# A change to a kernel

A Trainium2 kernel in raw Bass. Each change is traced through the code before it is run; then its result is given, and at the end why.

## The inputs

From the reference program:

~~~python
kernel_name = 'mk_recurrent_d2_jaxref_r4_5c9c62'
~~~

The reference program's inputs, by name, type and shape:

~~~text
L0_attn_x: float32 [8, 512, 256]
L0_attn_W_in: float32 [256, 64]
L0_attn_b_in: float32 [64]
L0_attn_W_gate: float32 [256, 256]
L0_attn_b_gate: float32 [256]
L0_attn_A: float32 [64, 64]
L0_attn_Bm: float32 [64, 64]
L0_attn_C: float32 [256, 64]
L0_attn_D: float32 [256, 64]
L0_attn_W_out: float32 [256, 256]
L0_attn_b_out: float32 [256]
L0_ffn_wf: float32 [256, 256]
L0_ffn_uf: float32 [256, 256]
L0_ffn_bf: float32 [256]
L0_ffn_wi: float32 [256, 256]
L0_ffn_ui: float32 [256, 256]
L0_ffn_bi: float32 [256]
L0_ffn_wc: float32 [256, 256]
L0_ffn_uc: float32 [256, 256]
L0_ffn_bc: float32 [256]
L0_ffn_wo: float32 [256, 256]
L0_ffn_uo: float32 [256, 256]
L0_ffn_bo: float32 [256]
L0_ffn_in_c: float32 [256]
L1_attn_W_key: float32 [256, 256]
L1_attn_W_query: float32 [256, 256]
L1_attn_W_value: float32 [256, 256]
L1_attn_W_proj: float32 [256, 256]
L1_ffn_prototypes: float32 [32, 256]
L1_ffn_B: float32 [32, 16, 256]
L1_ffn_A: float32 [32, 256, 16]
L1_ffn_bias: float32 [32, 256]
L1_ffn_temp: float32 []
~~~

## The kernel

This version passes the check below. Parts that the changes do not touch are left out, as marked.

~~~python
from contextlib import ExitStack
import concourse.bass as bass
from concourse import mybir
F32 = mybir.dt.float32
BF16 = mybir.dt.bfloat16
U32 = mybir.dt.uint32
ALU = mybir.AluOpType
ACT = mybir.ActivationFunctionType
AX = mybir.AxisListType
B, T, D = 8, 512, 256
ST = 64
P = 128
KT = D // P
NT = T // P
H, HD = 16, 16
NP, RANK = 32, 16
NR = NP * RANK
HALF = T // 2
HT = NT // 2
STEPS = T // B // 2
EPS = 1e-5
SPLIT = 3
PAIRS = [(0, 0), (0, 1), (0, 2), (1, 0), (1, 1), (2, 0)]
BLOCKS = [(0, 3), (3, 2), (5, 1)]
KS = len(PAIRS) * HD
# ... lines 26 to 30 left out
G = 4
GH = H // G
# ... lines 33 to 40 left out
LEAD = 6
# ... lines 42 to 45 left out
        self.sem, self.per, self.step, self.credit = handle, per, step, credit
    def at(self, it, n):
        return it * (self.per * self.step) + (n * self.step + self.credit)
def two_layers(nc, a, out):
    ctx = ExitStack()
    with ctx:
        def sb(name, shape, dt=F32):
            return ctx.enter_context(nc.sbuf_tensor(name, shape, dt))
        def sem(name):
            return ctx.enter_context(nc.semaphore(name))
# ... lines 56 to 65 left out
        HU = sb("HU", [P, B, T])
        w_cd = sb("w_cd", [P, D])
        w_out = sb("w_out", [P, KT, D])
        w_qk = sb("w_qk", [P, 2, KT, D])
# ... lines 70 to 75 left out
        ident = sb("ident", [P, P])
# ... lines 77 to 80 left out
        mhalf = sb("mhalf", [P, NT])
        eps = sb("eps", [P, NT])
        iota = sb("iota", [P, NP])
        ones = sb("ones", [P, P])
        p2 = sb("p2", [P, NP])
        ntemp = sb("ntemp", [P, 1])
        atemp = sb("atemp", [P, 1])
        bout = sb("bout", [P, D])
        UC = sb("UC", [P, NT, D])
# ... lines 90 to 92 left out
        XT = sb("XT", [P, KT, T])
        GT = sb("GT", [P, KT, T])
        WX = sb("WX", [P, NT, D])
        X1 = sb("X1", [P, NT, D])
        XNB = sb("XNB", [P, NT, D])
        YS = sb("YS", [P, KT, T])
        SG = sb("SG", [P, NT, D])
        S1 = sb("S1", [P, NT, D])
        XT1 = sb("XT1", [P, KT, T])
        QF = sb("QF", [P, 2 * KT, T])
        QB = sb("QB", [P, SPLIT, 2 * KT, T], BF16)
        OS = sb("OS", [P, T])
# ... lines 105 to 107 left out
        stb = sb("stb", [P, 2 * NT])
        amv = sb("amv", [P, B, HT, 2])
        abn = sb("abn", [P, B, HT, 6])
        minus = sb("minus", [P, NT])
        bnst = sb("bnst", [P, NT, 6])
        mv = sb("mv", [P, NT, 2])
        rst = sb("rst", [P, NT])
        mrs = sb("mrs", [P, NT])
        half1 = sb("half1", [P, 1])
        x2 = sb("x2", [P, NT])
# ... lines 118 to 130 left out
        AT = sb("AT", [P, NT, D])
# ... lines 132 to 153 left out
        w_uo = part(KT, D)
# ... lines 155 to 157 left out
        XB = part(2, KT, HALF)
        CT = part(KT, T)
# ... lines 160 to 168 left out
        ptsq = SG2[:, 0, 0:KT * NP].rearrange("p (a b) -> p a b", b=NP)
# ... lines 170 to 173 left out
        VA = part(NT, H, 32)
        R1 = YS[:, :, :].rearrange("p a b -> p (a b)").rearrange("p (t o) -> p t o", t=NT)
        bo = OS[:, 0:D]
        HMS = (HM, QF[:, 3, :])
        AO = QF[:, 0:KT, :]
        PS = ctx.enter_context(nc.psum_tensor("PS", [P, 8, 512], F32))
        ld_in = sem("ld_in")
        ld_w = sem("ld_w")
        ld_b = sem("ld_b")
        const = sem("const")
        init = sem("init")
# ... lines 185 to 204 left out
        b_xt = count("b_xt", 2)
        b_u = count("b_u", 2)
        b_ue = count("b_ue", 2)
        b_sx = [dcount(f"b_sx{e}", 1) for e in range(2)]
        a_ss = sem("a_ss")
        c_x = [dcount(f"c_x{n}", 1) for n in range(2)]
        c_u = [count(f"c_u{n}", 1) for n in range(2)]
# ... lines 212 to 216 left out
        c_c = count("c_c", 2 * 4, 5)
        c_hs = [count(f"c_hs{n}", n + 1) for n in range(2)]
        c_gs = dcount("c_gs", 2)
# ... lines 220 to 225 stand in the diff
        f_act = sem("f_act")
        f_set = sem("f_set")
        l_xt, l_gt, l_wx, l_x, l_st = (dcount(n, 1) for n in ("l_xt", "l_gt", "l_wx", "l_x", "l_st"))
        x_n = count("x_n", NT)
        y_mm = count("y_mm", KT)
        y_v = count("y_v", KT)
        y_p = count("y_p", 2)
        g_h = count("g_h", 1)
        p_xn = count("p_xn", 1)
        p_hq = count("p_hq", 1)
        g_t = count("g_t", 3)
        p_sg = count("p_sg", 1)
        s_mm = count("s_mm", 2)
        s_v = count("s_v", 2)
        s_p = count("s_p", 2)
        n_st = count("n_st", 2 * NT)
        n_rs = count("n_rs", 2)
        n_mr = count("n_mr", 2)
        n_xn = count("n_xn", NT)
        n_x2 = count("n_x2", NT)
        n_tr = count("n_tr", KT)
        n_xt = count("n_xt", KT)
        q_mm = count("q_mm", 4)
        q_e = count("q_e", 4)
        q_r = count("q_r", 4)
        q_1 = count("q_1", 2)
        q_2 = count("q_2", 2)
# ... lines 253 to 268 left out
        m_ld = [dcount(f"m_ld{n}", 2) for n in range(G)]
# ... lines 270 to 306 left out
        loads_b = [
            (w_uo, rows(a["uoT"])), (w_cd[0:ST, :], a["CT"]), (w_cd[ST:P, :], a["DT"]),
            (w_out[:, :, :], rows(a["W_out"])),
            (QF[:, 0, :].rearrange("p (k n) -> p k n", k=KT), rows(a["WqT"])),
            (QF[:, 1, :].rearrange("p (k n) -> p k n", k=KT), rows(a["WkT"])), (w_v[:, :, :], rows(a["WvT"])),
            (w_pr[:, :, :], rows(a["WpT"])), (w_b[:, :, :], rows(a["BT"])), (w_a[:, :, :], rows(a["AT"])),
# ... lines 313 to 317 left out
        def _(sp):
# ... lines 319 to 323 left out
            def hold():
                sp.sem_inc(carried, 1)
# ... lines 326 to 362 left out
            def pair(it, late, more):
                at = it + late * (B // 2)
                for e in range(2):
                    if not late:
                        if more:
                            sp.wait_ge(b_xn.sem, b_xn.at(it, e + 1))
                            hold()
                            load_late(it + 1, e)
                        save_late(it, e)
                    save_half(it, e, late)
                    sp.wait_ge(c_z.sem, c_z.at(at, 5 * (e + 1)))
                    hold()
                    if more:
                        load_half(it + 1, e, late)
                    else:
                        load_half(0, e, 1)
            with sp.Fori(0, B // 2 - 1) as it:
                pair(it, 0, True)
            for e in range(2):
                sp.wait_ge(b_sx[e].sem, b_sx[e].at(B // 2 - 1, 0))
            pair(B // 2 - 1, 0, False)
            for e in range(2):
                sp.wait_ge(b_sx[e].sem, b_sx[e].at(B // 2, 0))
# ... lines 386 to 393 stand in the diff
                hold()
                sp.wait_ge(p_sg.sem, p_sg.at(b, 0))
                hold()
                sp.wait_ge(x_n.sem, x_n.at(b, 0))
                sp.dma_start(XT[:, :, :], xt_d[one].rearrange("o p k t -> p (o k) t")).then_inc(l_xt.sem, 16)
                sp.dma_start(GT[:, :, :], gt_d[one].rearrange("o p k t -> p (o k) t")).then_inc(l_gt.sem, 16)
                sp.dma_start(WX[:, :, :], wx_d[one].rearrange("o p j d -> p (o j) d")).then_inc(l_wx.sem, 16)
                sp.dma_start(stb[:, :], st_d[one].rearrange("o p c -> p (o c)")).then_inc(l_st.sem, 16)
            def load_rows(b):
                sp.wait_ge(x_sv.sem, x_sv.at(b, 0))
                hold()
# ... lines 405 to 464 left out
                    load_operands(b + 1, 2, True)
            sp.wait_ge(c_gs.sem, c_gs.at(B // 2 + 1, 0))
            sp.wait_ge(c_ws.sem, c_ws.at(B // 2 + 1, 0))
# ... lines 468 to 473 stand in the diff
            sp.wait_ge(c_ws.sem, 16 * (2 * B + 1))
            load_gates(1)
            save_x1(0)
            load_rows(1)
# ... lines 478 to 483 stand in the diff
                stage1(b, True, True)
                stage2(b, True)
                stage3(b, True)
# ... lines 487 to 496 left out
        def _(pool):
# ... lines 498 to 566 left out
            with pool.Fori(0, B // 2) as it:
                pool.wait_ge(c_u[1].sem, c_u[1].at(it, 1))
# ... lines 569 to 571 left out
                pool.wait_ge(c_hs[0].sem, c_hs[0].at(it, 1))
                late_deviations(it, 1)
                pool.wait_ge(b_sc.sem, b_sc.at(it, 2))
                pool.wait_ge(b_ue.sem, b_ue.at(it, 2))
# ... lines 576 to 594 stand in the diff
            def gate_states(b):
                pool.wait_ge(y_v.sem, y_v.at(b, KT))
                pool.wait_ge(g_h.sem, g_h.at(b, 1))
                g_.tensor_tensor(YS[:, :, :], YS[:, :, :], GT[:, :, :], ALU.mult).then_inc(y_p.sem, 1)
                pool.wait_ge(y_p.sem, y_p.at(b, 1))
                g_.tensor_tensor(YS[:, :, :], YS[:, :, :], XT[:, :, :], ALU.add).then_inc(y_p.sem, 1)
            def add_bias(b):
                pool.wait_ge(x_n.sem, x_n.at(b, NT))
                g_.tensor_tensor(XNB[:, :, :], XNB[:, :, :],
                                 bout[:, :].unsqueeze(1).to_broadcast([P, NT, D]), ALU.add
                                 ).then_inc(p_xn.sem, 1)
            def gate_hidden(b):
                pool.wait_ge(g_t.sem, g_t.at(b, 3))
                g_.tensor_tensor(SG[:, :, :], SG[:, :, :], WX[:, :, :], ALU.mult).then_inc(p_sg.sem, 1)
            def residual(b):
                pool.wait_ge(p_sg.sem, p_sg.at(b, 1))
                pool.wait_ge(s_v.sem, s_v.at(b, 2))
                g_.tensor_tensor(S1[:, :, :], S1[:, :, :], SG[:, :, :], ALU.mult).then_inc(s_p.sem, 1)
# ... lines 613 to 627 stand in the diff
                                 near[:, :, :].rearrange("p a b -> p (a b)"), halves[:, :], ALU.pow
                                 ).then_inc(d_p.sem, 1)
            def stage1(b, more, more2):
                if more2:
                    add_final(b + 2)
# ... lines 633 to 635 left out
            def stage3(b, more2):
                if more2:
                    gate_hidden(b + 2)
                    gate_states(b + 2)
                    add_bias(b + 2)
            def stage0(b, more):
# ... lines 642 to 653 stand in the diff
            gate_states(1)
            add_bias(1)
            stage0(0, True)
            with pool.Fori(0, B - 2) as b:
# ... lines 658 to 664 left out
        def _(pe):
# ... lines 666 to 670 left out
            def turn_rows(bank, rows_of, done):
                for k in range(KT):
                    for j in range(HT):
                        mm = pe.transpose(PS[:, bank, k * HALF + j * P:k * HALF + (j + 1) * P],
                                          rows_of[:, j, k * P:(k + 1) * P], ident[:, :])
                mm.then_inc(done, 1)
            def project_in(bank, turned_rows, done):
                for k in range(KT):
                    mm = pe.matmul(PS[ST:P, bank, 0:HALF], w_in[:, k], turned_rows[:, k], start=(k == 0),
                                   stop=(k == KT - 1))
                mm.then_inc(done, 1)
            for i in range(B + 1):
# ... lines 683 to 686 left out
                    turn_rows(i % 4, xnp[i % 4], a_tr)
                if i:
                    pe.wait_ge(a_xt, i)
# ... lines 690 to 701 stand in the diff
                pe.wait_ge(b_xn.sem, b_xn.at(it, e + 1))
                pe.wait_ge(b_xt.sem, b_xt.at(it, e))
                turn_rows(5, xnp[e], b_tr.sem)
            def late_project(it, e):
# ... lines 706 to 712 stand in the diff
                    for k in range(KT):
                        work.append((PS[:, z, m * HALF:(m + 1) * HALF], w_x[:, z, k, m * P:(m + 1) * P],
                                     XB[:, n, k], m == k == 0, False, None, z, m))
                for z, m in gates:
                    for k in range(KT):
                        work.append((PS[:, z, m * HALF:(m + 1) * HALF], w_c[:, z, k, m * P:(m + 1) * P],
                                     CT[:, k, late * HALF:(late + 1) * HALF], False, k == KT - 1,
                                     c_z if m == k == 1 else None, z, m))
                for m in range(KT):
                    for k in range(KT):
                        work.append((PS[:, 3, m * HALF:(m + 1) * HALF], w_gate[:, k, m * P:(m + 1) * P],
# ... lines 724 to 731 left out
                for s, (o, lhs, rhs, first, last, done, z, m) in enumerate(work):
# ... lines 733 to 743 left out
                    if s == len(gates) * KT:
                        pe.wait_ge(c_c.sem, c_c.at(b, 4 * n))
                    mm = pe.matmul(o, lhs, rhs, start=first, stop=last, skip_group_check=True)
                    if done:
                        mm.then_inc(done.sem, 1)
                    if not late and s == 14:
# ... lines 750 to 770 stand in the diff
                return PS[:, bank + j // 2, j % 2 * D:(j % 2 + 1) * D]
            def mix(b, m, after):
                if m == 0 and after:
                    pe.wait_ge(e_v.sem, e_v.at(b - 2, 2))
                hu = HU[:, bass.ds(b, 1), :].rearrange("p o t -> p (o t)")
                pe.matmul(PS[:, 6 + m, :], w_cd[:, m * P:(m + 1) * P], hu, start=True, stop=True
                          ).then_inc(y_mm.sem, 1)
            def leave(b, n):
                if n == 0:
                    pe.wait_ge(w_e.sem, w_e.at(b, 0))
                    pe.wait_ge(h_e.sem, h_e.at(b, 0))
                    pe.wait_ge(y_p.sem, y_p.at(b, 2))
                for j in (2 * n, 2 * n + 1):
                    for k in range(KT):
                        mm = pe.matmul(tokens(6, j), YS[:, k, j * P:(j + 1) * P], w_out[:, k],
                                       start=(k == 0), stop=(k == KT - 1))
                mm.then_inc(s_mm.sem, 1)
            def normal_turn(b):
                pe.wait_ge(v_e.sem, v_e.at(b - 1, 2))
                pe.wait_ge(n_xn.sem, n_xn.at(b, NT))
                for k in range(KT):
                    for j in range(NT):
                        mm = pe.transpose(PS[:, 6 + k, j * P:(j + 1) * P], S1[:, j, k * P:(k + 1) * P],
                                          ident[:, :])
                    mm.then_inc(n_tr.sem, 1)
            def query_key(b, n):
                if n == 0:
                    pe.wait_ge(n_xt.sem, n_xt.at(b, KT))
                elif n > 1:
                    pe.wait_ge(q_r.sem, q_r.at(b, n - 1))
                for k in range(KT):
                    mm = pe.matmul(PS[:, 6 + n % 2, :], w_qk[:, n // 2, k, n % 2 * P:(n % 2 + 1) * P],
                                   XT1[:, k], start=(k == 0), stop=(k == KT - 1))
                mm.then_inc(q_mm.sem, 1)
            def distance(b):
                pe.wait_ge(q_r.sem, q_r.at(b, 3))
                for j in range(NT):
                    for k in range(KT):
                        mm = pe.matmul(PS[:, 6, j * NP:(j + 1) * NP], XT1[:, k, j * P:(j + 1) * P],
# ... lines 810 to 990 left out
            def stage3(b, more, more2):
                side = {0: [lambda: values(b, 2)], 2: [lambda: values_turn(b, 2)]}
                if more2:
                    side[1] = [lambda: mix(b + 2, 0, True)]
                    side[2].append(lambda: mix(b + 2, 1, True))
# ... lines 996 to 998 left out
                        side.setdefault(4 + j, []).append(lambda j=j: low_rank_turn(b + 1, j, more2))
                    side[8] = [lambda: weights_turn(b + 1)]
                stage(b, 3, side, (b + 1, 0) if more else None)
# ... lines 1002 to 1018 stand in the diff
            pe.wait_ge(init, 8)
            pe.wait_ge(q_r.sem, q_r.at(0, 4))
            pe.wait_ge(d_v.sem, d_v.at(0, 1))
            for m in range(KT):
                mix(1, m, False)
# ... lines 1024 to 1027 left out
            pe.wait_ge(y_v.sem, y_v.at(1, 2))
# ... lines 1029 to 1050 left out
        def _(act):
            s_ = nc.scalar
# ... lines 1053 to 1056 left out
            for i in range(B + 1):
# ... lines 1058 to 1060 left out
                if i:
                    act.wait_ge(a_u, i)
                    s_.activation(HU[ST:P, i - 1, 0:HALF], PS[ST:P, 4 + (i - 1) % 2, 0:HALF], ACT.Identity,
                                  bias=b_in[ST:P, 0:1]).then_inc(a_ue, 1)
            act.wait_ge(ld_w, 16 * len(loads))
            s_.mul(b_z[:, 0:2], b_z[:, 0:2], 0.5).then_inc(act_init, 1)
            s_.mul(b_z[:, 3], b_z[:, 3], 0.5).then_inc(act_init, 1)
# ... lines 1068 to 1070 left out
            def take_turned(it, e):
                act.wait_ge(b_tr.sem, b_tr.at(it, e + 1))
                act.wait_ge(b_sx[e].sem, b_sx[e].at(it, 0))
                s_.copy(xtl[e], PS[:, 5, :].rearrange("p (k t) -> p k t", k=KT)).then_inc(b_xt.sem, 1)
            def take_inputs(it, e):
# ... lines 1076 to 1082 stand in the diff
                    nxt = (step + 1) % (2 * STEPS)
                    if s == 0:
                        act.wait_ge(c_hs[n].sem, c_hs[n].at(b, 0))
                    s_.activation(HB[0:ST, nxt], PS[0:ST, 7, 0:B], ACT.Tanh).then_inc(c_h.sem, 1)
                    if s in tasks:
                        z, m = tasks[s]
                        if m == 0:
                            act.wait_ge(c_z.sem, c_z.at(b, 5 * n + z + 1))
                            if z < 3:
                                act.wait_ge(c_c.sem, c_c.at(b, 4 * n))
                            else:
                                act.wait_ge(c_gs.sem, c_gs.at(b, n))
                        dst = TG[:, z, m] if z < 3 else GS[:, m]
                        s_.activation(dst, PS[:, z, m * HALF:(m + 1) * HALF], ACT.Tanh,
                                      bias=b_z[:, z, m:m + 1], scale=(1.0 if z == 2 else 0.5)
                                      ).then_inc(c_t.sem, 1)
                    if not late and s == 16:
# ... lines 1100 to 1110 stand in the diff
            def normal_again(b, half):
                if half == 0:
                    act.wait_ge(l_st.sem, l_st.at(b, 1))
                    act.wait_ge(l_x.sem, l_x.at(b, 1))
                    act.wait_ge(s_v.sem, s_v.at(b, 0))
                for j in (2 * half, 2 * half + 1):
                    s_.activation(XNB[:, j], X1[:, j], ACT.Identity, scale=stb[:, j:j + 1],
                                  bias=stb[:, NT + j:NT + j + 1]).then_inc(x_n.sem, 1)
            def hidden(b, n):
                if n == 0:
                    act.wait_ge(p_hq.sem, p_hq.at(b, 1))
                    s_.activation(WX[:, :, :], WX[:, :, :], ACT.Tanh).then_inc(g_t.sem, 1)
                elif n == 1:
                    act.wait_ge(g_t.sem, g_t.at(b, 1))
                    act.wait_ge(s_p.sem, s_p.at(b, 0))
                    act.wait_ge(n_x2.sem, n_x2.at(b, 0))
                    s_.activation(SG[:, :, :], WX[:, :, :], ACT.Tanh, scale=0.5).then_inc(g_t.sem, 1)
                else:
                    act.wait_ge(g_t.sem, g_t.at(b, 2))
                    s_.activation(SG[:, :, :], SG[:, :, :], ACT.Identity, scale=0.5, bias=half1[:, 0:1]
                                  ).then_inc(g_t.sem, 1)
            def open_gate(b):
                act.wait_ge(l_gt.sem, l_gt.at(b, 1))
                s_.activation(GT[:, :, :], GT[:, :, :], ACT.Identity, scale=0.5, bias=half1[:, 0:1]
                              ).then_inc(g_h.sem, 1)
            def normalise(b, upto):
                act.wait_ge(n_mr.sem, n_mr.at(b, 2))
                for j in range(upto):
                    s_.activation(S1[:, j], X1[:, j], ACT.Identity, scale=rst[:, j:j + 1],
                                  bias=mrs[:, j:j + 1]).then_inc(n_xn.sem, 1)
# ... lines 1141 to 1155 left out
            def take_normal(b, upto):
                act.wait_ge(v_mm.sem, v_mm.at(b, 0))
                for k in range(upto):
                    act.wait_ge(n_tr.sem, n_tr.at(b, k + 1))
                    s_.copy(XT1[:, k], PS[:, 6 + k, :]).then_inc(n_xt.sem, 1)
            def square(b, half):
                act.wait_ge(n_xn.sem, n_xn.at(b, NT))
                for j in (2 * half, 2 * half + 1):
                    s_.activation(SG[:, j], S1[:, j], ACT.Square, accum_out=x2[:, j:j + 1]
                                  ).then_inc(n_x2.sem, 1)
            def take_query_key(b, n):
                if n == 0:
                    act.wait_ge(q_st.sem, q_st.at(b, 0))
                act.wait_ge(q_mm.sem, q_mm.at(b, n + 1))
                s_.copy(QB[:, 0, n], PS[:, 6 + n % 2, :]).then_inc(q_e.sem, 1)
            def middle(b, c):
                act.wait_ge(q_r.sem, q_r.at(b, KT * (c + 1)))
                s_.copy(QB[:, 1, c * KT:(c + 1) * KT], QF[:, c * KT:(c + 1) * KT]).then_inc(q_1.sem, 1)
# ... lines 1174 to 1256 left out
            def stage3(b, more, more2):
                side = {1: [lambda: take_values(b, 2)]}
                if more2:
                    side[0] = [lambda: hidden(b + 2, 2)]
                    side[2] = [lambda: normal_again(b + 2, 0)]
                    side[3] = [lambda: normal_again(b + 2, 1)]
                if more:
                    side[6] = [lambda: maxima_high(b + 1, 0)]
                    side[7] = [lambda: take_maxima(b + 1, 0)]
                    for j in range(NT):
                        side.setdefault(4 + j, []).append(lambda j=j: take_low_rank(b + 1, j))
# ... lines 1268 to 1286 stand in the diff
                hidden(1, n)
            for half in range(2):
                normal_again(1, half)
# ... lines 1290 to 1313 left out
        def _(dve):
# ... lines 1315 to 1318 left out
            def hold():
                v_.memset(scratch[:, :], 0.0)
            v_.memset(HB[0:ST, 0], 0.0)
            v_.memset(w_ab[:, ST:], 0.0).then_inc(init, 1)
            def aggregate(st, b, base, parts, to):
                dve.wait_ge(st.sem, st.at(b, base + NT))
                hold()
                for j in range(NT):
                    v_.bn_aggr(to[:, j], parts[:, j]).then_inc(st.sem, 1)
# ... lines 1328 to 1358 left out
            def normalise_late(it, e):
# ... lines 1360 to 1369 left out
                for j in range(HT):
                    mm = v_.tensor_scalar(xnp[e][:, j], xin[e][:, j], amv[:, e, j, 0:1],
                                          est[:, e, 0, j:j + 1], ALU.subtract, ALU.mult)
                mm.then_inc(b_xn.sem, 1)
            def half(b, n, late):
# ... lines 1375 to 1380 left out
                dve.wait_ge(c_c.sem, c_c.at(b, 4 * n + 2))
                v_.tensor_tensor(c, c, CA, ALU.add).then_inc(c_c.sem, 1)
                dve.wait_ge(c_c.sem, c_c.at(b, 4 * n + 3))
                v_.tensor_scalar(c, c, 0.5, None, ALU.mult).then_inc(c_c.sem, 1)
                dve.wait_ge(c_z.sem, c_z.at(b, 5 * n + 5))
                dve.wait_ge(c_ws.sem, c_ws.at(b, n))
                v_.tensor_copy(WS, PS[:, 4, :].rearrange("p (j d) -> p j d", d=D)).then_inc(c_w.sem, 1)
            with dve.Fori(0, B // 2) as it:
                for n in range(2):
                    normalise_late(it, n)
# ... lines 1391 to 1408 stand in the diff
                dve.wait_ge(y_mm.sem, y_mm.at(b, m + 1))
                v_.tensor_tensor(YS[:, m], PS[:, 6 + m, :], XT[:, m], ALU.subtract).then_inc(y_v.sem, 1)
            def left(b, n):
                if n == 0:
                    dve.wait_ge(p_xn.sem, p_xn.at(b, 1))
                dve.wait_ge(s_mm.sem, s_mm.at(b, n + 1))
                v_.tensor_tensor(S1[:, 2 * n:2 * n + 2], PS[:, 6 + n, :].rearrange("p (j d) -> p j d", d=D),
                                 XNB[:, 2 * n:2 * n + 2], ALU.add).then_inc(s_v.sem, 1)
            def gather_statistics(b):
                dve.wait_ge(s_p.sem, s_p.at(b, 2))
# ... lines 1419 to 1422 left out
            def remainder(b, n):
                if n == 0:
                    dve.wait_ge(z_mm.sem, z_mm.at(b - 1, 0))
                    dve.wait_ge(q_1.sem, q_1.at(b, 0))
                    dve.wait_ge(h_t.sem, h_t.at(b, 0))
                dve.wait_ge(q_e.sem, q_e.at(b, n + 1))
                v_.tensor_tensor(QF[:, n], PS[:, 6 + n % 2, :], QB[:, 0, n], ALU.subtract).then_inc(q_r.sem, 1)
            def last(b, c):
                dve.wait_ge(q_1.sem, q_1.at(b, c + 1))
                v_.tensor_tensor(QB[:, 2, c * KT:(c + 1) * KT], QF[:, c * KT:(c + 1) * KT],
                                 QB[:, 1, c * KT:(c + 1) * KT], ALU.subtract).then_inc(q_2.sem, 1)
# ... lines 1434 to 1582 left out
            def stage3(b, more, more2):
                side = {6: [lambda: divide(b, 2)]}
                if more2:
                    side[4] = [lambda: mixed(b + 2, 0)]
                    side[6].insert(0, lambda: mixed(b + 2, 1))
                if more:
                    side[8] = [lambda: weigh(b + 1, 0)]
                    side[10] = [lambda: weigh(b + 1, 1), lambda: weigh(b + 1, 2)]
                    stage(side, (b + 1, 0))
# ... lines 1592 to 1629 stand in the diff
            for m in range(KT):
                mixed(1, m)
            choose(0)
            dve.wait_ge(f_set, 2)
# ... lines 1634 to 1695 left out
~~~

## The check

Each version is built for the chip and then run in the instruction-level simulator with its race detector on. The run must end, and the outputs must be finite and agree with the reference within bounds. A version can fail by a data race, a semaphore race, a deadlock, NaN or inf, wrong values, a read of memory that it has not written, or a refusal by the build. The simulator fills memory that was never written with NaN and refuses most reads of bytes that still belong to an earlier tile.

## Change 1, to the kernel above

~~~diff
--- before.py
+++ after.py
@@ -220,6 +220,16 @@
         c_ws = dcount("c_ws", 2)
         f_p2 = sem("f_p2")
         f_y = sem("f_y")
+        f_pp = sem("f_pp")
+        f_u = sem("f_u")
+        f_w = sem("f_w")
+        f_t = sem("f_t")
+        f_s = sem("f_s")
+        f_rs = sem("f_rs")
+        f_mr = sem("f_mr")
+        f_tr = sem("f_tr")
+        f_xt = sem("f_xt")
+        f_q = sem("f_q")
         w_p = sem("w_p")
         f_e = sem("f_e")
         f_pe = sem("f_pe")
@@ -386,8 +396,7 @@
             sp.wait_ge(b_sc.sem, b_sc.at(B // 2, 0))
             sp.dma_start(st_d.rearrange("b p c -> p b c"), sst[:, :, :, :].rearrange("p b c j -> p b (c j)")
                          ).then_inc(a_ss, 16)
-            with sp.Fori(0, B // 2 - 1) as it:
-                pair(it, 1, True)
+            pair(0, 1, True)
             def load_gates(b):
                 one = bass.ds(b, 1)
                 sp.wait_ge(y_p.sem, y_p.at(b, 0))
@@ -468,6 +477,8 @@
             sp.wait_ge(a_ss, 16)
             load_gates(0)
             load_rows(0)
+            with sp.Fori(1, B // 2 - 1) as it:
+                pair(it, 1, True)
             save_half(B // 2 - 1, 0, 1)
             save_half(B // 2 - 1, 1, 1)
             sp.wait_ge(c_gs.sem, 16 * (2 * B + 1))
@@ -478,6 +489,8 @@
             for n in range(SPLIT):
                 save_operands(0, n)
             for g in range(G):
+                if g == 2:
+                    sp.wait_ge(m_ld[0].sem, m_ld[0].at(0, 2))
                 load_operands(0, g, False)
             stage0(0, True, first=True)
             with sp.Fori(0, B - 2) as b:
@@ -576,19 +589,27 @@
                 give_inputs(it + 1, 0)
                 keep_states(it, 1)
                 give_inputs(it + 1, 1)
+            pool.wait_ge(c_u[1].sem, c_u[1].at(B // 2, 1))
+            g_.memset(VA[:, :, :, :], 0.0).then_inc(f_set, 1)
+            pool.wait_ge(f_set, 1)
+            g_.memset(VA[:, :, :, HD:HD + 1], 1.0).then_inc(f_set, 1)
+            pool.wait_ge(f_set, 2)
             with pool.Fori(B // 2, B - 1) as it:
                 for n in range(2):
                     keep_states(it, n)
                     give_inputs(it + 1, n)
+            pool.wait_ge(c_u[1].sem, c_u[1].at(B - 1, 1))
+            pool.wait_ge(n_st.sem, n_st.at(0, NT))
+            g_.tensor_tensor(rst[:, 0:HT], mv[:, 0:HT, 1], eps[:, 0:HT], ALU.add).then_inc(f_rs, 1)
+            g_.tensor_tensor(mrs[:, 0:HT], mv[:, 0:HT, 0], minus[:, 0:HT], ALU.mult).then_inc(f_mr, 1)
+            pool.wait_ge(f_rs, 1)
+            g_.tensor_tensor(rst[:, 0:HT], rst[:, 0:HT], mhalf[:, 0:HT], ALU.pow).then_inc(f_rs, 1)
+            pool.wait_ge(f_rs, 2)
+            pool.wait_ge(f_mr, 1)
+            g_.tensor_tensor(mrs[:, 0:HT], mrs[:, 0:HT], rst[:, 0:HT], ALU.mult).then_inc(f_mr, 1)
+            pool.wait_ge(f_mr, 2)
             for n in range(2):
                 keep_states(B - 1, n, 1)
-            pool.wait_ge(f_pe, 1)
-            pool.wait_ge(f_act, 1)
-            pool.wait_ge(c_gs.sem, 16 * (2 * B + 1))
-            pool.wait_ge(c_ws.sem, 16 * (2 * B + 1))
-            g_.memset(VA[:, :, :, :], 0.0).then_inc(f_set, 1)
-            pool.wait_ge(f_set, 1)
-            g_.memset(VA[:, :, :, HD:HD + 1], 1.0).then_inc(f_set, 1)
             def add_final(b):
                 pool.wait_ge(l_wx.sem, l_wx.at(b, 1))
                 g_.tensor_tensor(WX[:, :, :], WX[:, :, :], UC[:, :, :], ALU.add).then_inc(p_hq.sem, 1)
@@ -613,15 +634,16 @@
                 pool.wait_ge(s_p.sem, s_p.at(b, 1))
                 pool.wait_ge(l_x.sem, l_x.at(b, 1))
                 g_.tensor_tensor(X1[:, :, :], X1[:, :, :], S1[:, :, :], ALU.add).then_inc(s_p.sem, 1)
-            def deviations(b):
+            def deviations(b, start=0):
+                of = slice(start, NT)
                 pool.wait_ge(n_st.sem, n_st.at(b, 2 * NT))
-                g_.tensor_tensor(rst[:, :], mv[:, :, 1], eps[:, :], ALU.add).then_inc(n_rs.sem, 1)
-                g_.tensor_tensor(mrs[:, :], mv[:, :, 0], minus[:, :], ALU.mult).then_inc(n_mr.sem, 1)
+                g_.tensor_tensor(rst[:, of], mv[:, of, 1], eps[:, of], ALU.add).then_inc(n_rs.sem, 1)
+                g_.tensor_tensor(mrs[:, of], mv[:, of, 0], minus[:, of], ALU.mult).then_inc(n_mr.sem, 1)
                 pool.wait_ge(n_rs.sem, n_rs.at(b, 1))
-                g_.tensor_tensor(rst[:, :], rst[:, :], mhalf[:, :], ALU.pow).then_inc(n_rs.sem, 1)
+                g_.tensor_tensor(rst[:, of], rst[:, of], mhalf[:, of], ALU.pow).then_inc(n_rs.sem, 1)
                 pool.wait_ge(n_mr.sem, n_mr.at(b, 1))
                 pool.wait_ge(n_rs.sem, n_rs.at(b, 2))
-                g_.tensor_tensor(mrs[:, :], mrs[:, :], rst[:, :], ALU.mult).then_inc(n_mr.sem, 1)
+                g_.tensor_tensor(mrs[:, of], mrs[:, of], rst[:, of], ALU.mult).then_inc(n_mr.sem, 1)
             def roots(b):
                 pool.wait_ge(d_v.sem, d_v.at(b, 5))
                 g_.tensor_tensor(near[:, :, :].rearrange("p a b -> p (a b)"),
@@ -642,12 +664,11 @@
                 if more:
                     residual(b + 1)
                     deviations(b + 1)
+            pool.wait_ge(c_hs[1].sem, c_hs[1].at(B, 0))
+            pool.wait_ge(ld_b, 16 * len(loads_b))
+            deviations(0, HT)
             pool.wait_ge(f_e, 2)
-            pool.wait_ge(ld_b, 16 * len(loads_b))
-            add_final(0)
-            add_bias(0)
-            gate_hidden(0)
-            deviations(0)
+            pool.wait_ge(q_2.sem, q_2.at(0, 2))
             add_final(1)
             roots(0)
             gate_hidden(1)
@@ -690,12 +711,6 @@
                     if i >= 3:
                         pe.wait_ge(a_ue, i - 2)
                     project_in(4 + (i - 1) % 2, xtp[i - 1], a_u)
-            for n in range(LEAD):
-                pe.matmul(PS[:, 6, :], ident[:, :], XB[:, n % 2].rearrange("p k t -> p (k t)"),
-                          start=True, stop=True)
-            for n in range(2):
-                pe.wait_ge(c_u[n].sem, c_u[n].at(0, 1))
-                pe.wait_ge(c_x[n].sem, c_x[n].at(0, 1))
             pe.wait_ge(init, 2)
             pe.wait_ge(ld_w, 16 * len(loads))
             def late_turn(it, e):
@@ -706,7 +721,7 @@
                 pe.wait_ge(b_xt.sem, b_xt.at(it, e + 1))
                 pe.wait_ge(b_ue.sem, b_ue.at(it, e))
                 project_in(6, xtl[e], b_u.sem)
-            def half(b, n, late, it):
+            def half(b, n, late, it, side={}):
                 work = []
                 gates = [(z, m) for z in range(3) for m in range(KT)]
                 for z, m in gates:
@@ -750,21 +765,83 @@
                         late_turn(it, n)
                     if not late and s == 19:
                         late_project(it, n)
-            for late in range(2):
-                with pe.Fori(0, B // 2) as it:
-                    for n in range(2):
-                        half(it + late * (B // 2), n, late, it)
-            pe.wait_ge(init, 3)
-            for k in range(KT):
-                pe.matmul(PS[:, 5, 0:NP], ones[:, :], ptsq[:, k], start=(k == 0), stop=(k == KT - 1))
-            pe.wait_ge(ld_b, 16 * len(loads_b))
+                    if s in side:
+                        side[s]()
+            for n in range(2):
+                pe.wait_ge(c_u[n].sem, c_u[n].at(0, 1))
+                pe.wait_ge(c_x[n].sem, c_x[n].at(0, 1))
+            for n in range(LEAD):
+                pe.matmul(PS[:, 6, :], ident[:, :], XB[:, n % 2].rearrange("p k t -> p (k t)"),
+                          start=True, stop=True)
+            with pe.Fori(0, B // 2) as it:
+                for n in range(2):
+                    half(it, n, 0, it)
+            with pe.Fori(B // 2, B - 1) as it:
+                for n in range(2):
+                    half(it, n, 1, it)
+            def prototype_lengths():
+                pe.wait_ge(init, 3)
+                pe.wait_ge(b_xt.sem, b_xt.at(B // 2, 0))
+                pe.wait_ge(b_ue.sem, b_ue.at(B // 2, 0))
+                for k in range(KT):
+                    mm = pe.matmul(PS[:, 6, 0:NP], ones[:, :], ptsq[:, k], start=(k == 0), stop=(k == KT - 1))
+                mm.then_inc(f_pp, 1)
+            def cell_out(bank, of):
+                for j in of:
+                    for k in range(KT):
+                        mm = pe.matmul(PS[:, bank, j % 2 * D:(j % 2 + 1) * D], CT[:, k, j * P:(j + 1) * P],
+                                       w_uo[:, k], start=(k == 0), stop=(k == KT - 1))
+                return mm
+            def early_cell_out():
+                pe.wait_ge(ld_b, 16 * len(loads_b))
+                pe.wait_ge(c_c.sem, c_c.at(B // 2, 0))
+                cell_out(5, range(HT)).then_inc(f_u, 1)
+            def half_mix(n):
+                for m in range(KT):
+                    mm = pe.matmul(PS[:, 6, m * HALF:(m + 1) * HALF], w_cd[:, m * P:(m + 1) * P],
+                                   HU[:, 0, n * HALF:(n + 1) * HALF], start=True, stop=True)
+                mm.then_inc(y_mm.sem, 1)
+            def early_mix():
+                pe.wait_ge(f_p2, 1)
+                for n in range(2):
+                    pe.wait_ge(c_hs[n].sem, c_hs[n].at(B // 2, 0))
+                half_mix(0)
+            def half_leave(bank, n):
+                pe.wait_ge(y_p.sem, y_p.at(0, n + 1))
+                for j in (2 * n, 2 * n + 1):
+                    for k in range(KT):
+                        mm = pe.matmul(PS[:, bank, j % 2 * D:(j % 2 + 1) * D], YS[:, k, j * P:(j + 1) * P],
+                                       w_out[:, k], start=(k == 0), stop=(k == KT - 1))
+                mm.then_inc(s_mm.sem, 1)
+            def early_leave():
+                pe.wait_ge(f_e, 1)
+                half_leave(5, 0)
+            def early_turn():
+                pe.wait_ge(n_xn.sem, n_xn.at(0, HT))
+                for k in range(KT):
+                    for j in range(HT):
+                        mm = pe.transpose(PS[:, 6, k * HALF + j * P:k * HALF + (j + 1) * P],
+                                          S1[:, j, k * P:(k + 1) * P], ident[:, :])
+                mm.then_inc(f_tr, 1)
+            def half_query_key(bank, p, n):
+                for m in range(KT):
+                    for k in range(KT):
+                        mm = pe.matmul(PS[:, bank, m * HALF:(m + 1) * HALF], w_qk[:, p, k, m * P:(m + 1) * P],
+                                       XT1[:, k, n * HALF:(n + 1) * HALF], start=(k == 0), stop=(k == KT - 1))
+                mm.then_inc(q_mm.sem, 1)
+            def early_query():
+                pe.wait_ge(w_p, 2)
+                pe.wait_ge(s_v.sem, s_v.at(0, 1))
+                pe.wait_ge(f_xt, 1)
+                half_query_key(5, 0, 0)
+            def early_key():
+                half_query_key(6, 1, 0)
+            half(B - 1, 0, 1, None, {1: prototype_lengths, 2: early_cell_out, 6: early_mix, 13: early_leave})
+            half(B - 1, 1, 1, None, {5: early_turn, 9: early_query, 11: early_key})
             pe.wait_ge(c_c.sem, 8 * B + c_c.credit)
             pe.wait_ge(c_t.sem, 16 * B + c_t.credit)
-            for j in range(NT):
-                for k in range(KT):
-                    mm = pe.matmul(PS[:, j // 2, j % 2 * D:(j % 2 + 1) * D], CT[:, k, j * P:(j + 1) * P],
-                                   w_uo[:, k], start=(k == 0), stop=(k == KT - 1))
-            mm.then_inc(f_pe, 1)
+            cell_out(0, range(HT, NT)).then_inc(f_pe, 1)
+            pe.wait_ge(q_r.sem, q_r.at(0, 2))
             for n in range(2):
                 pe.wait_ge(c_hs[n].sem, c_hs[n].at(B, 0))
             def tokens(bank, j):
@@ -1002,17 +1079,21 @@
             def fill(n):
                 for _ in range(n):
                     pe.matmul(PS[:, 5, 0:D], ident[:, :], w_out[:, 0], start=True, stop=True)
-            for m in range(KT):
-                mix(0, m, False)
-            pe.wait_ge(f_p2, 1)
+            half_mix(1)
             fill(FILL[0])
-            for n in range(2):
-                leave(0, n)
+            half_leave(7, 1)
             fill(FILL[1])
-            normal_turn(0)
-            pe.wait_ge(w_p, 2)
-            for n in range(4):
-                query_key(0, n)
+            pe.wait_ge(y_v.sem, y_v.at(0, 2))
+            pe.wait_ge(s_v.sem, s_v.at(0, 2))
+            pe.wait_ge(n_xn.sem, n_xn.at(0, NT))
+            for k in range(KT):
+                for j in range(HT, NT):
+                    mm = pe.transpose(PS[:, 6 + k, (j - HT) * P:(j - HT + 1) * P],
+                                      S1[:, j, k * P:(k + 1) * P], ident[:, :])
+                mm.then_inc(n_tr.sem, 1)
+            pe.wait_ge(n_xt.sem, n_xt.at(0, KT))
+            half_query_key(6, 0, 1)
+            half_query_key(7, 1, 1)
             distance(0)
             pe.wait_ge(f_e, 2)
             pe.wait_ge(f_p2, 1)
@@ -1076,7 +1157,7 @@
                 act.wait_ge(b_u.sem, b_u.at(it, e + 1))
                 s_.activation(HU[ST:P, bass.ds(2 * it + e, 1), HALF:].rearrange("p o t -> p (o t)"),
                               PS[ST:P, 6, 0:HALF], ACT.Identity, bias=b_in[ST:P, 0:1]).then_inc(b_ue.sem, 1)
-            def half(b, n, late, it):
+            def half(b, n, late, it, side={}):
                 for s in range(STEPS):
                     step = n * STEPS + s
                     act.wait_ge(c_mm.sem, c_mm.at(b, step + 1))
@@ -1100,11 +1181,23 @@
                         take_turned(it, n)
                     if not late and s == 22:
                         take_inputs(it, n)
+                    if s in side:
+                        side[s]()
             act.wait_ge(a_sx, 16 * B)
-            for late in range(2):
-                with act.Fori(0, B // 2) as it:
-                    for n in range(2):
-                        half(it + late * (B // 2), n, late, it)
+            with act.Fori(0, B // 2) as it:
+                for n in range(2):
+                    half(it, n, 0, it)
+            with act.Fori(B // 2, B - 1) as it:
+                for n in range(2):
+                    half(it, n, 1, it)
+            def early_hidden():
+                act.wait_ge(f_w, 1)
+                s_.activation(WX[:, 0:HT], WX[:, 0:HT], ACT.Tanh).then_inc(f_t, 1)
+            def early_gate():
+                act.wait_ge(f_t, 1)
+                s_.activation(SG[:, 0:HT], WX[:, 0:HT], ACT.Tanh, scale=0.5).then_inc(f_t, 1)
+            half(B - 1, 0, 1, None, {8: early_hidden, 10: early_gate})
+            half(B - 1, 1, 1, None)
             act.wait_ge(c_h.sem, 2 * STEPS * B + 1)
             act.wait_ge(c_t.sem, 16 * B + c_t.credit)
             act.sem_inc(f_act, 1)
@@ -1268,19 +1361,32 @@
                     side[8] = [lambda: take_weights(b + 1)]
                 stage(b, 3, side)
             act.wait_ge(init, 8)
-            open_gate(0)
-            for half in range(2):
-                normal_again(0, half)
-            for n in range(3):
-                hidden(0, n)
-            normalise(0, 2)
-            take_normal(0, 1)
-            for half in range(2):
-                square(0, half)
-            for n in range(4):
-                take_query_key(0, n)
-            middle(0, 0)
-            middle(0, 1)
+            def early_square(n):
+                act.wait_ge(n_xn.sem, n_xn.at(0, 2 * (n + 1)))
+                act.wait_ge(s_p.sem, s_p.at(0, n + 1))
+                for j in (2 * n, 2 * n + 1):
+                    s_.activation(SG[:, j], S1[:, j], ACT.Square, accum_out=x2[:, j:j + 1]
+                                  ).then_inc(n_x2.sem, 1)
+            early_square(0)
+            act.wait_ge(p_hq.sem, p_hq.at(0, 1))
+            s_.activation(WX[:, HT:], WX[:, HT:], ACT.Tanh).then_inc(g_t.sem, 1)
+            act.wait_ge(g_t.sem, g_t.at(0, 1))
+            for j in range(HT, NT):
+                s_.activation(SG[:, j], WX[:, j], ACT.Tanh, scale=0.5).then_inc(g_t.sem, 1)
+            act.wait_ge(n_mr.sem, n_mr.at(0, 2))
+            s_.activation(S1[:, 2], X1[:, 2], ACT.Identity, scale=rst[:, 2:3], bias=mrs[:, 2:3]
+                          ).then_inc(n_xn.sem, 1)
+            act.wait_ge(n_tr.sem, n_tr.at(0, 1))
+            s_.copy(XT1[:, 0, HALF:], PS[:, 6, 0:HALF]).then_inc(n_xt.sem, 1)
+            for c in range(2):
+                act.wait_ge(q_mm.sem, q_mm.at(0, 3 + c))
+                s_.copy(QB[:, 0, c * KT:(c + 1) * KT, HALF:], PS[:, 6 + c, :].rearrange("p (k t) -> p k t", k=KT)
+                        ).then_inc(q_e.sem, 1)
+            for c in range(2):
+                act.wait_ge(q_r.sem, q_r.at(0, 3 + c))
+                s_.copy(QB[:, 1, c * KT:(c + 1) * KT, HALF:], QF[:, c * KT:(c + 1) * KT, HALF:]
+                        ).then_inc(q_1.sem, 1)
+            early_square(1)
             open_gate(1)
             second_odds(0)
             for n in range(3):
@@ -1391,18 +1497,93 @@
                     half(it, n, 0)
             v_.memset(K6[KS:P, :, :], 1.0).then_inc(init, 1)
             v_.memset(wmt[:, :, :], 0.0).then_inc(init, 1)
-            with dve.Fori(B // 2, B) as it:
+            with dve.Fori(B // 2, B - 2) as it:
                 for n in range(2):
                     half(it, n, 1)
+            half(B - 2, 0, 1)
             dve.wait_ge(ld_b, 16 * len(loads_b))
             for n in range(2):
                 v_.tensor_copy(w_qk[:, n].rearrange("p k (d h) -> p k d h", h=H),
                                QF[:, n, :].rearrange("p (k h d) -> p k d h", k=KT, h=H)).then_inc(w_p, 1)
-            dve.wait_ge(f_pe, 1)
-            v_.tensor_copy(p2[:, :], PS[:, 5, 0:NP]).then_inc(f_p2, 1)
-            for n in range(2):
-                v_.tensor_tensor(UC[:, 2 * n:2 * n + 2], PS[:, n, :].rearrange("p (j d) -> p j d", d=D),
-                                 bo[:, :].unsqueeze(1).to_broadcast([P, 2, D]), ALU.add).then_inc(f_e, 1)
+            dve.wait_ge(l_gt.sem, l_gt.at(0, 1))
+            v_.tensor_scalar(GT[:, :, :], GT[:, :, :], 0.5, 0.5, ALU.mult, ALU.add).then_inc(g_h.sem, 1)
+            dve.wait_ge(l_st.sem, l_st.at(0, 1))
+            dve.wait_ge(l_x.sem, l_x.at(0, 1))
+            for j in range(NT):
+                v_.tensor_scalar(XNB[:, j], X1[:, j], stb[:, j:j + 1], stb[:, NT + j:NT + j + 1], ALU.mult, ALU.add
+                                 ).then_inc(x_n.sem, 1)
+            dve.wait_ge(x_n.sem, x_n.at(0, NT))
+            v_.tensor_tensor(XNB[:, :, :], XNB[:, :, :], bout[:, :].unsqueeze(1).to_broadcast([P, NT, D]), ALU.add
+                             ).then_inc(p_xn.sem, 1)
+            half(B - 2, 1, 1)
+            def on_tokens(bank):
+                return PS[:, bank, :].rearrange("p (j d) -> p j d", d=D)
+            def on_channels(bank):
+                return PS[:, bank, :].rearrange("p (k t) -> p k t", k=KT)
+            def gated_input(n):
+                to = slice(n * HALF, (n + 1) * HALF)
+                dve.wait_ge(y_mm.sem, y_mm.at(0, n + 1))
+                dve.wait_ge(l_xt.sem, l_xt.at(0, 1))
+                v_.tensor_tensor(YS[:, :, to], on_channels(6), XT[:, :, to], ALU.subtract).then_inc(y_v.sem, 1)
+                dve.wait_ge(y_v.sem, y_v.at(0, n + 1))
+                dve.wait_ge(g_h.sem, g_h.at(0, 1))
+                v_.tensor_tensor(YS[:, :, to], YS[:, :, to], GT[:, :, to], ALU.mult).then_inc(f_y, 1)
+                dve.wait_ge(f_y, 2 * n + 1)
+                v_.tensor_tensor(YS[:, :, to], YS[:, :, to], XT[:, :, to], ALU.add).then_inc(y_p.sem, 1)
+            def gated_rows(bank, n):
+                of = slice(n * HT, (n + 1) * HT)
+                dve.wait_ge(p_xn.sem, p_xn.at(0, 1))
+                dve.wait_ge(s_mm.sem, s_mm.at(0, n + 1))
+                v_.tensor_tensor(S1[:, of], on_tokens(bank), XNB[:, of], ALU.add).then_inc(s_v.sem, 1)
+                dve.wait_ge(s_v.sem, s_v.at(0, n + 1))
+                v_.scalar_tensor_tensor(out=S1[:, of], in0=S1[:, of], scalar=0.5, in1=SG[:, of], op0=ALU.mult,
+                                        op1=ALU.mult).then_inc(f_y, 1)
+                dve.wait_ge(f_y, 2 * n + 2)
+                v_.tensor_tensor(X1[:, of], X1[:, of], S1[:, of], ALU.add).then_inc(s_p.sem, 1)
+                dve.wait_ge(s_p.sem, s_p.at(0, n + 1))
+                hold()
+                for j in range(n * HT, (n + 1) * HT):
+                    v_.bn_stats(bnst[:, j], X1[:, j]).then_inc(n_st.sem, 1)
+                dve.wait_ge(n_st.sem, n_st.at(0, NT * n + HT))
+                hold()
+                for j in range(n * HT, (n + 1) * HT):
+                    v_.bn_aggr(mv[:, j], bnst[:, j]).then_inc(n_st.sem, 1)
+            dve.wait_ge(f_pp, 1)
+            v_.tensor_copy(p2[:, :], PS[:, 6, 0:NP]).then_inc(f_p2, 1)
+            dve.wait_ge(f_u, 1)
+            v_.tensor_tensor(UC[:, 0:HT], on_tokens(5), bo[:, :].unsqueeze(1).to_broadcast([P, HT, D]), ALU.add
+                             ).then_inc(f_e, 1)
+            dve.wait_ge(f_e, 1)
+            dve.wait_ge(l_wx.sem, l_wx.at(0, 1))
+            v_.tensor_tensor(WX[:, 0:HT], WX[:, 0:HT], UC[:, 0:HT], ALU.add).then_inc(f_w, 1)
+            gated_input(0)
+            v_.tensor_tensor(WX[:, HT:], WX[:, HT:], bo[:, :].unsqueeze(1).to_broadcast([P, HT, D]), ALU.add
+                             ).then_inc(f_w, 1)
+            dve.wait_ge(f_t, 2)
+            v_.scalar_tensor_tensor(out=SG[:, 0:HT], in0=SG[:, 0:HT], scalar=1.0, in1=WX[:, 0:HT], op0=ALU.add,
+                                    op1=ALU.mult).then_inc(f_s, 1)
+            dve.wait_ge(f_s, 1)
+            gated_rows(5, 0)
+            half(B - 1, 0, 1)
+            dve.wait_ge(f_mr, 2)
+            for j in range(HT):
+                v_.tensor_scalar(S1[:, j], X1[:, j], rst[:, j:j + 1], mrs[:, j:j + 1], ALU.mult, ALU.add
+                                 ).then_inc(n_xn.sem, 1)
+            dve.wait_ge(f_tr, 1)
+            v_.tensor_copy(XT1[:, :, 0:HALF], on_channels(6)).then_inc(f_xt, 1)
+            for c in range(2):
+                of = slice(c * KT, (c + 1) * KT)
+                dve.wait_ge(q_mm.sem, q_mm.at(0, c + 1))
+                v_.tensor_copy(QB[:, 0, of, 0:HALF], on_channels(5 + c)).then_inc(q_e.sem, 1)
+                dve.wait_ge(q_e.sem, q_e.at(0, c + 1))
+                v_.tensor_tensor(QF[:, of, 0:HALF], on_channels(5 + c), QB[:, 0, of, 0:HALF], ALU.subtract
+                                 ).then_inc(q_r.sem, 1)
+                dve.wait_ge(q_r.sem, q_r.at(0, c + 1))
+                v_.tensor_copy(QB[:, 1, of, 0:HALF], QF[:, of, 0:HALF]).then_inc(f_q, 1)
+                dve.wait_ge(f_q, 2 * c + 1)
+                v_.tensor_tensor(QB[:, 2, of, 0:HALF], QF[:, of, 0:HALF], QB[:, 1, of, 0:HALF], ALU.subtract
+                                 ).then_inc(f_q, 1)
+            half(B - 1, 1, 1)
             def mixed(b, m):
                 if m == 0:
                     dve.wait_ge(l_xt.sem, l_xt.at(b, 1))
@@ -1592,38 +1773,31 @@
                     weigh(b + 1, 3)
                 else:
                     stage(side, None)
-            dve.wait_ge(f_p2, 1)
-            for m in range(KT):
-                mixed(0, m)
-                dve.wait_ge(y_v.sem, y_v.at(0, m + 1))
-                dve.wait_ge(g_h.sem, g_h.at(0, 1))
-                v_.tensor_tensor(YS[:, m], YS[:, m], GT[:, m], ALU.mult).then_inc(f_y, 1)
-                dve.wait_ge(f_y, m + 1)
-                v_.tensor_tensor(YS[:, m], YS[:, m], XT[:, m], ALU.add).then_inc(y_p.sem, 1)
+            dve.wait_ge(f_pe, 1)
+            dve.wait_ge(f_w, 2)
+            v_.tensor_tensor(WX[:, HT:], on_tokens(0), WX[:, HT:], ALU.add).then_inc(p_hq.sem, 1)
+            gated_input(1)
+            v_.tensor_tensor(UC[:, HT:], on_tokens(0), bo[:, :].unsqueeze(1).to_broadcast([P, HT, D]), ALU.add
+                             ).then_inc(f_e, 1)
+            dve.wait_ge(g_t.sem, g_t.at(0, 3))
+            v_.scalar_tensor_tensor(out=SG[:, HT:], in0=SG[:, HT:], scalar=1.0, in1=WX[:, HT:], op0=ALU.add,
+                                    op1=ALU.mult).then_inc(p_sg.sem, 1)
             dve.wait_ge(p_sg.sem, p_sg.at(0, 1))
-            dve.wait_ge(l_x.sem, l_x.at(0, 1))
-            for n in range(2):
-                of = slice(2 * n, 2 * n + 2)
-                left(0, n)
-                dve.wait_ge(s_v.sem, s_v.at(0, n + 1))
-                v_.tensor_tensor(S1[:, of], S1[:, of], SG[:, of], ALU.mult).then_inc(f_y, 1)
-                dve.wait_ge(f_y, KT + n + 1)
-                v_.tensor_tensor(X1[:, of], X1[:, of], S1[:, of], ALU.add).then_inc(s_p.sem, 1)
-                dve.wait_ge(s_p.sem, s_p.at(0, n + 1))
-                hold()
-                for j in (2 * n, 2 * n + 1):
-                    v_.bn_stats(bnst[:, j], X1[:, j]).then_inc(n_st.sem, 1)
-            aggregate(n_st, 0, 0, bnst, mv)
+            gated_rows(7, 1)
             dve.wait_ge(n_mr.sem, n_mr.at(0, 2))
-            for j in (2, 3):
-                v_.tensor_scalar(S1[:, j], X1[:, j], rst[:, j:j + 1], mrs[:, j:j + 1], ALU.mult, ALU.add
-                                 ).then_inc(n_xn.sem, 1)
+            v_.tensor_scalar(S1[:, 3], X1[:, 3], rst[:, 3:4], mrs[:, 3:4], ALU.mult, ALU.add).then_inc(n_xn.sem, 1)
             dve.wait_ge(n_tr.sem, n_tr.at(0, 2))
-            v_.tensor_copy(XT1[:, 1], PS[:, 7, :]).then_inc(n_xt.sem, 1)
-            for n in range(4):
-                remainder(0, n)
-            last(0, 0)
-            last(0, 1)
+            v_.tensor_copy(XT1[:, 1, HALF:], PS[:, 7, 0:HALF]).then_inc(n_xt.sem, 1)
+            for c in range(2):
+                of = slice(c * KT, (c + 1) * KT)
+                dve.wait_ge(q_e.sem, q_e.at(0, 3 + c))
+                v_.tensor_tensor(QF[:, of, HALF:], on_channels(6 + c), QB[:, 0, of, HALF:], ALU.subtract
+                                 ).then_inc(q_r.sem, 1)
+            for c in range(2):
+                of = slice(c * KT, (c + 1) * KT)
+                dve.wait_ge(q_1.sem, q_1.at(0, c + 1))
+                v_.tensor_tensor(QB[:, 2, of, HALF:], QF[:, of, HALF:], QB[:, 1, of, HALF:], ALU.subtract
+                                 ).then_inc(q_2.sem, 1)
             take_distance(0)
             distance(0)
             odds_apart(0)
~~~

### Trace

1. The hunks, in order.
- H1: ten new plain semaphores, `f_pp` to `f_q`.
- H2, H3: SP runs `pair(0, 1, True)` alone, then `load_gates(0)` and `load_rows(0)`, then late pairs 1 and 2. This touches XT, GT, WX, stb, X1 and the `c_z` waits.
- H4: SP waits on `m_ld[0]` before group 2.
- H5: Pool's VA memsets move ahead of the late loop and lose the waits on `f_pe`, `f_act`, `c_gs`, `c_ws`. New rst and mrs work for tiles 0:2 uses `f_rs`, `f_mr`.
- H6, H7: `deviations` takes a start. Pool drops batch 0's `add_final`, `add_bias`, `gate_hidden` and gains waits on `c_hs[1]`, `q_2`.
- H8 to H11: PE's warm-up moves and trip 7 is peeled, with side work in banks 5 and 6. After the loop its new work uses banks 0, 6, 7.
- H12 to H14: ACT peels trip 7 and handles WX, SG, XT1, QB in halves.
- DVE peels trips 6 and 7, takes over GT and XNB for batch 0 and works on its YS, S1, X1, QF, QB in halves.

2. Do the counters keep their per-batch totals for batch 0?
- `y_mm`: two `half_mix` calls give 2. `y_v`, `y_p`, `s_mm`, `s_v`, `s_p` each get 2.
- `x_n` gets 4. `g_h`, `p_xn`, `p_hq`, `p_sg` each get 1. `g_t` gets 1 + 2 = 3.
- `n_st`: each `gated_rows` gives 2 + 2, total 8. Its waits are `NT * n + HT` = 2 and 6, Pool waits for 4 and 8.
- `n_xn`: DVE 2, ACT 1, DVE 1 = 4. `n_x2` gets 4, `n_tr` 2, `n_xt` 2.
- `q_mm`, `q_e`, `q_r` get 2 + 2 = 4 each. `q_1` and `q_2` get 2 each.
- `f_y` is met at 1, 2, 3, 4 in DVE order, and `f_e` reaches 2.
The totals match the `count` constants. The credits set by `count` are in lines left out.

3. Bank 6 in trip 7. The warm-up writes it, now after `init` 2, `ld_w`, `c_u`, `c_x`. `prototype_lengths` waits `b_ue.at(4, 0)` = 8 plus credit, which covers ACT's last `take_inputs` read. DVE copies p2 after `f_pp`. `early_mix` waits `f_p2`, and `gated_input(0)` waits `y_mm` 1.
Does `early_turn` overwrite bank 6 under that read? It waits `n_xn` 2, which DVE raises after `f_mr` 2. DVE had earlier waited `y_v` 1, the completion of that read. Closed.
`early_key` has no wait of its own, but it follows `early_query`, whose `pe.wait_ge(f_xt, 1)` is the completion of DVE's bank 6 copy. `half_mix(1)` follows `pe.wait_ge(q_r.sem, q_r.at(0, 2))`, the last early reader.

4. Bank 5. `early_cell_out` follows the wait `b_xt.at(4, 0)`, so `take_turned` has finished reading. `early_leave` waits `f_e` 1, the UC read. `early_query` waits `s_v` 1, the `gated_rows(5, 0)` read. `fill` follows `q_r` 2.
Each group opens with `start=(k == 0)`, or with `start=True` in `fill`. The Trainium skill, PSUM — Partial Sum Buffer, states that a first matmul clears bits and not data, and that matmuls complete in program order. Here each group closes before the next opens, so finished columns survive.

5. Banks 6 and 7 after the loop. `half_leave(7, 1)` writes the recurrence bank after `c_hs[n].at(B, 0)` and `y_p` 2; whether ACT's last bank 7 tanh is covered by `c_hs` lies in lines left out. The transposes wait `y_v` 2, `s_v` 2, `n_xn` 4. ACT reads bank 6 after `n_tr` 1, DVE reads bank 7 after `n_tr` 2, and `half_query_key` waits `n_xt` 2. DVE's remainders wait `q_e` 3 and 4, so they never share a bank with ACT's copy of the same bank. `distance(0)` waits `q_r` 3 for bank 6. Bank 0 is read twice by DVE only, after `f_pe`, and PE later waits `f_e` 2.

6. QF holds the staged Wq and Wk. DVE copies them to `w_qk` with `w_p`, then overwrites `QF[:, 0:2, 0:HALF]` after `q_mm` 1, which PE raises after `w_p` 2. Ordered.
`HMS = (HM, QF[:, 3, :])` also aliases QF. With c = 1, DVE writes `QF[:, 2:4, 0:HALF]` while the recurrence still runs. The users of HMS are left out; `remainder` waits on `h_t`, which points to the later stages.

7. Values of the rewritten gate. Old: SG = (0.5·tanh(0.5·W) + 0.5)·W, then S1·SG. New: SG = (tanh + 1)·W, then (S1·0.5)·SG, the same product. WX high becomes WX + bo + bank 0, equal to WX + UC. `early_cell_out` reads CT columns 0:256 after `c_c.at(4, 0)`; late trips use columns 256:512.

8. S1 and SG reuse. `S1[:, 0:2]` is normalised after `f_mr` 2, which follows `n_st` 4 and so `s_p` 1. `early_square(0)` overwrites `SG[:, 0:2]` after `s_p` 1 and `n_xn` 2. ACT's write of `S1[:, 2]` waits `n_mr` 2, behind `n_st` 8. `early_square(1)` waits `s_p` 2 and `n_xn` 4. The waits on `n_xn` are for 2 and 4, and only the first two DVE increments can give 2, since ACT's needs `n_mr` 2.

9. Batch 1 on the shared buffers. `load_gates(1)` waits `y_p`, `p_sg`, `x_n` at (1, 0). `p_sg` comes from DVE after `g_t` 3 and `f_w` 2, covering every WX reader. `add_final(1)` reads UC after `f_e` 2. `hidden(1, 1)` waits `s_p` 2 and `n_x2` 4.
YS: `mixed(1, m)` overwrites it after `y_mm`, raised by PE matmuls later than `half_leave`. `bo = OS[:, 0:D]` is read by DVE after its `ld_b` wait.

10. Is there a cycle? PE at trip 7, step 13, waits `y_p` 1. DVE raises it before `half(B - 1, 0, 1)` and needs only `f_pp`, `f_u`, `y_mm` 1, all from steps 1, 2, 6. `f_t` 2 comes from ACT steps 8 and 10, which need `f_w` 1. `gated_rows(5, 0)` needs step 13.
Pool waits `n_st` 4 before `keep_states(7, n, 1)`, after giving both trip 7 inputs. `early_turn` needs DVE past `half(7, 0)` and `f_mr` 2; Pool's chain needs only `n_st` 4. The wait on `c_hs` in `early_mix`, at PE's step 6, is for `c_hs[n].at(B // 2, 0)` and concerns the trips before trip 4, already kept. No cycle appears in the printed lines.

11. The moved loads. `load_gates(0)` reads wx_d, gt_d, xt_d for batch 0 after `c_gs` and `c_ws` at (5, 0) = 160 plus credit, and `a_ss`. Batches 0 and 1 finish in late pair 0, now issued just before. The destinations are separate `sb` tensors.

12. The VA memsets. VA is `part(NT, H, 32)`, carved from a shared area whose allocator is left out. The four removed waits guarded the end of the loop; the new guard is `c_u[1].at(4, 1)`, after all early trips on Pool. Whether VA overlays only buffers dead by then cannot be formed from the printed lines. The same holds for H4's operands.

13. Legality. The new DVE ops take at most one PSUM input, all start at partition 0, and Pool touches no PSUM. Ten more semaphores count against the 256 on the core, of which some are reserved. Peeled trips pass integer b and `it` = None, used only when not late.

14. Weighing. No printed line shows a certain fault: counts close, banks 5, 6, 7 are handed over by completion waits, and the algebra is unchanged. Possible faults sit in unseen aliasing (VA, HMS) and would show as a data race. The riskiest printed access is `early_key` writing bank 6, closed by `pe.wait_ge(f_xt, 1)` in `early_query`. The version is expected to pass.

Verdict before the run: it passes the check (chance of passing: 62 in 100).

### Result

The version passed the check. It also gave the right result on a Trainium2 chip.

## Why change 1 passed

A near version failed with a data race:

~~~text
PsumBankConflict: PSUM bank conflict (core 0): Activation READ(PS) and the earlier PE WRITE(PS) both use PSUM bank 6, partitions 0-31, and nothing orders them: the earlier instruction is PE instruction #1181 and engine Activation is only synchronized with PE instructions through #1179.
Prior Instruction I-2266 :  PE Matmult out=[dt.float32@PS_set+3456:[[4096, 128], [1, 128]]] in=[dt.float32@ident_set:[[128, 128], [1, 128]], dt.float32@S1_set+896:[[1024, 128], [1, 128]]] start_tensor_calc=True stop_tensor_calc=True is_transpose=True tile_size=(128, 128) tile_position=(0, 0)  update:S[n_tr]++1
[cut]
~~~

From that version to this one:

~~~diff
--- before.py
+++ after.py
@@ -1085,13 +1085,13 @@
             fill(FILL[1])
             pe.wait_ge(y_v.sem, y_v.at(0, 2))
+            pe.wait_ge(s_v.sem, s_v.at(0, 2))
             pe.wait_ge(n_xn.sem, n_xn.at(0, NT))
             for k in range(KT):
                 for j in range(HT, NT):
-                    mm = pe.transpose(PS[:, 6, k * HALF + (j - HT) * P:k * HALF + (j - HT + 1) * P],
+                    mm = pe.transpose(PS[:, 6 + k, (j - HT) * P:(j - HT + 1) * P],
                                       S1[:, j, k * P:(k + 1) * P], ident[:, :])
                 mm.then_inc(n_tr.sem, 1)
             pe.wait_ge(n_xt.sem, n_xt.at(0, KT))
             half_query_key(6, 0, 1)
-            pe.wait_ge(s_v.sem, s_v.at(0, 2))
             half_query_key(7, 1, 1)
             distance(0)
@@ -1788,5 +1788,5 @@
             v_.tensor_scalar(S1[:, 3], X1[:, 3], rst[:, 3:4], mrs[:, 3:4], ALU.mult, ALU.add).then_inc(n_xn.sem, 1)
             dve.wait_ge(n_tr.sem, n_tr.at(0, 2))
-            v_.tensor_copy(XT1[:, 1, HALF:], PS[:, 6, HALF:]).then_inc(n_xt.sem, 1)
+            v_.tensor_copy(XT1[:, 1, HALF:], PS[:, 7, 0:HALF]).then_inc(n_xt.sem, 1)
             for c in range(2):
                 of = slice(c * KT, (c + 1) * KT)
~~~

The tightest place is the batch 0 transposes after the loop. `mm.then_inc(n_tr.sem, 1)` fires once per k. ACT reads `PS[:, 6, 0:HALF]` after `n_tr.at(0, 1)`, when only the two k = 0 transposes are complete and the two for k = 1 may still run. The output `PS[:, 6 + k, (j - HT) * P:(j - HT + 1) * P]` sends k = 1 to bank 7, which DVE reads after `n_tr.at(0, 2)`.

The near version wrote both k into bank 6, k = 1 at columns 256:512. In its message ACT is synchronized through PE #1179 and conflicts with #1181, two later: the transpose that updates `n_tr` and reads `S1_set+896` = 3·256 + 128, so j = 3, k = 1. It writes `PS_set+3456` = 6·512 + 384. The message is cut before it prints the reader, but it names an Activation read of bank 6, and the printed one that waits only for `n_tr.at(0, 1)` is `s_.copy(XT1[:, 0, HALF:], PS[:, 6, 0:HALF])`; ACT's next read of bank 6 waits `q_mm` 3, behind all four transposes.

The deciding rule comes from the Trainium skill, PSUM — Partial Sum Buffer: two engines on one bank and quadrant collide even at disjoint columns, with an error and wrong reads. The message applies the same rule. The near version on a chip: not run.

With bank 7 now written earlier, `pe.wait_ge(s_v.sem, s_v.at(0, 2))` moved ahead of the transposes, covering DVE's read in `gated_rows(7, 1)`.

The trace in hindsight. One statement is false as written: step 10 says DVE needs only `f_pp`, `f_u` and `y_mm` 1 to raise `y_p` 1, but it also waits for SP's loads (`l_gt`, `l_st`, `l_x`, `l_wx`, `l_xt`, `ld_b`), which the cycle check left out. Step 5 decided it: bank 6 read by ACT after `n_tr` 1, bank 7 by DVE after `n_tr` 2, transposes behind `s_v` 2. It did not spell out that the k = 1 transposes still run during ACT's read. Step 14 named `early_key` as riskiest; the near version's failure points to these transposes instead. Steps 5 (bank 7 and `c_hs`), 6 (HMS), 10 (waits inside PE's `half`) and 12 (VA, `m_ld`) rested on left-out lines; step 6's reading of `h_t` was a guess. The pass settles these for the race detector, shows no deadlock, and confirms step 7's algebra and step 2's counts.

To carry over. When a change splits PE output into parts signalled one increment at a time, check for each reader's wait value which PE writes may still be running and that none targets the reader's bank, since disjoint columns do not protect. If a write is moved to another bank, check that the wait on that bank's last reader stands before it.
